# A change to a kernel

A Trainium2 kernel in raw Bass. Each change is traced through the code before it is run; then its result is given, and at the end why.

## The inputs

From the reference program:

~~~python
kernel_name = 'mk_cond_seq_d1_seqx_r4_96e6b1'
~~~

The reference program's inputs, by name, type and shape:

~~~text
x: float32 [8, 512, 256]
cond_1024: float32 [8, 256]
L0_cond_Wc: float32 [256, 1536]
L0_cond_bc: float32 [1536]
L0_cond_Wq: float32 [256, 256]
L0_cond_bq: float32 [256]
L0_cond_Wk: float32 [256, 256]
L0_cond_bk: float32 [256]
L0_cond_Wv: float32 [256, 256]
L0_cond_bv: float32 [256]
L0_cond_Wo: float32 [256, 256]
L0_cond_bo: float32 [256]
L0_cond_W1: float32 [256, 1024]
L0_cond_b1: float32 [1024]
L0_cond_W2: float32 [1024, 256]
L0_cond_b2: float32 [256]
~~~

## The kernel

This version passes the check below. Parts that the changes do not touch are left out, as marked.

~~~python
from contextlib import ExitStack
import concourse.bass as bass
from concourse import mybir
F32 = mybir.dt.float32
F32R = mybir.dt.float32r
BF16 = mybir.dt.bfloat16
ALU = mybir.AluOpType
ACT = mybir.ActivationFunctionType
AXX = mybir.AxisListType.X
NB, S, H = 8, 512, 256
NH, DH = 16, 16
MLP = 4 * H
P = 128
KC = H // P
TT = S // P
JT = MLP // P
NSLOT = 6
PART_AT = ((0, 1, 2), (2, 1, 0))
SLOT_RUNS = (((0, 0, 3), (3, 0, 2), (5, 0, 1)), ((0, 0, 3), (3, 1, 2), (5, 2, 1)))
MROW = NSLOT * DH
KROWS = MROW + 2
G = 4
NG = NH // G
STEPS = NG * TT
EPS = 1e-5
QK_BANKS = (4, 5, 2, 3)
C_BLOCKS = (1, 0) + (3,) * (STEPS - 4) + (4, 4)
TURN_BLOCKS, QK_BLOCKS, V_BLOCKS = (1, 1), (0, 1, 0, 1), (0, 1, 0, 1)
UP_BLOCKS, DOWN_BLOCKS = (1, 1, 1), (2, 2, 2, 2, 2, 0, 0, 0)
assert sum(map(sum, (C_BLOCKS, TURN_BLOCKS, QK_BLOCKS, V_BLOCKS, UP_BLOCKS, DOWN_BLOCKS))) == NH * TT
HALF, EXTRA = NH * TT // 2, 8
OLD_BLOCKS = (4,) * 6 + (0,) * (STEPS - 6)
NEW_BLOCKS = (0,) * 6 + (4,) * (STEPS - 6)
OLD_TURN = 5
assert HALF + EXTRA + sum(OLD_BLOCKS) == NH * TT and OLD_TURN < STEPS // 2
WO_AT, LN2_AT, TURN_AT = 2, 5, 5
HB, HR = 2, 3
SH1, SC1, G1, SH2, SC2, G2 = range(6)
def dit_block(nc, x, c, Wc, bc, Wq, bq, Wk, bk, Wv, bv, Wo, bo, W1, b1, W2, b2, out,
              c6_scr, parts_scr, y_scr, r_scr):
    with ExitStack() as ctx:
        def sb(name, shape, dt=F32):
            return ctx.enter_context(nc.sbuf_tensor(name, shape, dt))
        def sem(name):
            return ctx.enter_context(nc.semaphore(name))
        ps = ctx.enter_context(nc.psum_tensor("ps", [P, 8, 512], F32))
        wqkvo = [sb(f"wqkvo_{n}", [P, 4, KC, H], F32R) for n in ("hi", "lo")]
        w1 = [sb(f"w1_{n}", [P, KC, MLP], F32R) for n in ("hi", "lo")]
        w2 = [sb(f"w2_{n}", [P, JT, H], F32R) for n in ("hi", "lo")]
        bo_b = sb("bo_b", [P, H])
        b2_b = sb("b2_b", [P, H])
        bias_t = sb("bias_t", [P, 3 * KC + JT])
# ... lines 53 to 55 left out
        ident = sb("ident", [P, P])
        mhalf = sb("mhalf", [P, TT])
        warm = sb("warm", [P, 2])
        mod = sb("mod", [P, 12, NB])
        xa = sb("xa", [P, TT, H])
# ... lines 61 to 70 left out
        kst = [sb(f"kst{n}", [P, NH, S], BF16) for n in (0, 1)]
        stage = qst[1][:].rearrange("p h s -> p (h s)").bitcast(F32).rearrange("p (n f) -> p n f", n=2)
        mlp_stage = kst[1][:].rearrange("p h s -> p (h s)").bitcast(F32)
        vaug = [sb(f"vaug{n}", [P, TT, NH, 2 * DH]) for n in (0, 1)]
        wc_half = [vaug[0][:].rearrange("p t h d -> p (t h d)")[:, 0:6 * H],
                   qst[0][:].rearrange("p h s -> p (h s)").bitcast(F32)[:, 0:6 * H]]
# ... lines 77 to 82 left out
        yc = sb("yc", [P, KC, S])
# ... lines 84 to 94 left out
        hh = sb("hh", [P, HR, S], F32R)
        hl = sb("hl", [P, HR, S], F32R)
        osb = xn[1]
        c_loaded, wc_loaded, bc_loaded, bias_loaded = sem("c_loaded"), sem("wc_loaded"), sem("bc_loaded"), sem("bias_loaded")
        wqkvo_loaded, wmlp_loaded, w_split = sem("wqkvo_loaded"), sem("wmlp_loaded"), sem("w_split")
        c6_written, warm_set = sem("c6_written"), sem("warm_set")
        const_set, ident_set, prep_dve, prep_pe, prep_act = (
            sem("const_set"), sem("ident_set"), sem("prep_dve"), sem("prep_pe"), sem("prep_act"))
        xa_loaded = sem("xa_loaded")
        xd_loaded = sem("xd_loaded")
        ga_loaded = sem("ga_loaded")
# ... lines 106 to 118 left out
        parts_written = [sem(f"parts_written_{w}{m}") for w in "qk" for m in range(KC)]
# ... lines 120 to 156 left out
        def schedule(step, engine):
            for i in (-2, -1, 0, 1):
                step(i, i % 2)
            with engine.Fori(2, 5, 2) as i:
                step(i, 0)
                step(i + 1, 1)
            for i in (6, 7, 8):
                step(i, i % 2)
        def runs(i, lag):
            return not isinstance(i, int) or 0 <= i + lag < NB
        def later(i, lag, n):
            return not isinstance(i, int) or i + lag >= n
        def final(b):
            return isinstance(b, int) and b == NB - 1
        def z_of(n, b):
            return rb if n == 1 and final(b) else z[n]
        def zh_of(n, b):
            return zh[0] if final(b) else zh[n]
        def zl_of(n, b):
            return zl[0] if final(b) else zl[n]
        def xn_of(n, b):
            return xd if n == 1 and final(b) else xn[n]
        def x1_of(b):
            return xa if final(b) else x1
        def c_blocks(i, s):
            return (OLD_BLOCKS[s], NEW_BLOCKS[s]) if isinstance(i, int) and i == 0 else (0, C_BLOCKS[s])
        def tail_blocks(i):
            new = NEW_BLOCKS if isinstance(i, int) and i == 0 else C_BLOCKS
            return NH * TT - sum(map(sum, (new, TURN_BLOCKS, QK_BLOCKS, V_BLOCKS)))
        def early(i):
            return isinstance(i, int) and i < 0
        block = ctx.enter_context(nc.Block())
        @block.sync
        def _(sp):
            sp.dma_start(stage[0:NB, 1, 0:H], c).then_inc(c_loaded, 16)
            for k in range(KC):
                sp.dma_start(wc_half[k], Wc[k * P:(k + 1) * P, :]).then_inc(wc_loaded, 16)
            sp.dma_start(xa[:], x[0].rearrange("(t p) f -> p t f", p=P)).then_inc(xa_loaded, 16)
            sp.dma_start(stage[0:NB, 1, 256:256 + 6 * H], bc.rearrange("(o f) -> o f", o=1).broadcast_to([NB, 6 * H]))\
                .then_inc(bc_loaded, 16)
            for n, w in enumerate((Wq, Wk, Wv, Wo)):
                sp.dma_start(stage[:, 0, n * 512:(n + 1) * 512].rearrange("p (c f) -> p c f", c=KC),
                             w.rearrange("(c p) f -> p c f", p=P)).then_inc(wqkvo_loaded, 16)
            at = 0
            for b, rows in ((bq, KC), (bk, KC), (bv, KC), (b1, JT)):
                sp.dma_start(stage[at:at + rows, 1, 1792:1920], b.rearrange("(c p) -> c p", p=P)).then_inc(bias_loaded, 16)
                at += rows
            sp.dma_start(mlp_stage[:, 0:2048].rearrange("p (c f) -> p c f", c=KC), W1.rearrange("(c p) f -> p c f", p=P))\
                .then_inc(wmlp_loaded, 16)
            sp.dma_start(mlp_stage[:, 2048:4096].rearrange("p (c f) -> p c f", c=JT), W2.rearrange("(c p) f -> p c f", p=P))\
                .then_inc(wmlp_loaded, 16)
            for d, b in ((bo_b, bo), (b2_b, b2)):
                sp.dma_start(d[:], b.rearrange("(o f) -> o f", o=1).broadcast_to([P, H])).then_inc(wmlp_loaded, 16)
            sp.wait_ge(prep_dve, 4)
            sp.dma_start(c6_scr[:], stage[0:NB, 1, 256:256 + 6 * H]).then_inc(c6_written, 16)
            def step(i, par):
                if runs(i, 2) and later(i, 2, 1) and not early(i) or early(i) and not later(i, 2, 1):
                    b = i + 3 if early(i) else i + 2
                    sp.wait_ge(tp_done[0], b)
                    sp.dma_start(xa[:], x[bass.ds(b, 1)].rearrange("o (t p) f -> p (o t) f", p=P)).then_inc(xa_loaded, 16)
                if runs(i, 0):
                    if later(i, 0, 1):
# ... lines 219 to 225 left out
                def load_maxima(stack, first, last, loaded):
                    for n in range(2):
                        sp.dma_start(stack[MROW + n:MROW + n + 1, first:last, :], mrow[0:last - first, n, :]).then_inc(loaded, 16)
# ... lines 229 to 241 left out
                def write_parts(b, j):
                    sp.wait_ge(part_l, 4 * b + j + 1)
                    for slot, part, n in SLOT_RUNS[j // 2]:
                        sp.dma_start(parts_scr[j, slot:slot + n].rearrange("n p s -> p n s"), parts[:, j, part:part + n, :])\
                            .then_inc(parts_written[j], 16)
                def load_stack(b, w, m):
                    stk = (qst, kst)[w][par]
                    sp.wait_ge(parts_written[2 * w + m], 48 * b + 48)
                    sp.dma_start(stk[0:MROW, 8 * m:8 * m + 8, :], parts_scr[2 * w + m].rearrange("n (d h) s -> (n d) h s", d=DH))\
                        .then_inc(stack_loaded[m], 16)
# ... lines 252 to 263 left out
                if runs(i, 0):
                    sp.wait_ge(r_written, 16 * i + 16)
                    for k in range(KC):
                        sp.dma_start(rb[:, k, :], r_scr[8 * k:8 * k + 8].unsqueeze(1).broadcast_to([8, DH, S])).then_inc(rb_loaded, 16)
                if runs(i, 2):
                    if early(i) and later(i, 2, 1):
                        sp.wait_ge(c6_written, 16)
                        sp.wait_ge(prep_pe, 4)
                        sp.wait_ge(w_split, 2)
                    load_stack(i + 2, 0, 0)
                    load_stack(i + 2, 0, 1)
                    if early(i) and later(i, 2, 1):
                        sp.wait_ge(const_set, 6)
                    load_stack(i + 2, 1, 0)
                    load_stack(i + 2, 1, 1)
                if early(i) and runs(i, 1):
# ... lines 280 to 290 left out
        def _(pool):
            pool.memset(ident[:], 0.0).then_inc(ident_set, 1)
            pool.wait_ge(ident_set, 1)
            pool.affine_select(out=ident[:], in_=ident[:], compare_op=ALU.not_equal, fill=1.0, base=0,
                               pattern=[[-1, P]], channel_multiplier=1).then_inc(ident_set, 1)
            pool.memset(warm[:], 0.0).then_inc(warm_set, 1)
            pool.memset(mhalf[:], -0.5).then_inc(const_set, 1)
            pool.wait_ge(const_set, 1)
            pool.memset(kst[0][MROW:KROWS, :, :], -1.0).then_inc(const_set, 1)
            pool.wait_ge(const_set, 2)
            pool.memset(vaug[1][:, :, :, DH:], 1.0).then_inc(const_set, 1)
            pool.wait_ge(const_set, 3)
            def mlp_weights():
                pool.wait_ge(w_split, 4)
                pool.tensor_tensor(w1[1][:].rearrange("p c f -> p (c f)"), mlp_stage[:, 0:2048],
                                   w1[0][:].rearrange("p c f -> p (c f)").bitcast(F32), ALU.subtract).then_inc(const_set, 1)
                pool.tensor_tensor(w2[1][:].rearrange("p c f -> p (c f)"), mlp_stage[:, 2048:4096],
                                   w2[0][:].rearrange("p c f -> p (c f)").bitcast(F32), ALU.subtract).then_inc(const_set, 1)
                pool.wait_ge(const_set, 6)
                pool.memset(kst[1][MROW:KROWS, :, :], -1.0).then_inc(const_set, 1)
            def norm(n, b):
                pool.wait_ge(stat_done[n], 3 * b + 3)
                pool.tensor_tensor(rstd[n][:], vare[n][:], mhalf[:], ALU.pow).then_inc(rstd_done[n], 1)
            def z_lo(n, b):
                pool.wait_ge(zh_done[n], 2 * b + 2)
                pool.tensor_tensor(zl[n][:], z[n][:], zh[n][:].bitcast(F32), ALU.subtract).then_inc(zl_done[n], 1)
            def step(i, par):
                if runs(i, -1) and not final(i - 1):
                    norm(1, i - 1)
                if runs(i, 2) and later(i, 2, 2):
                    norm(0, i + 2)
                if early(i) and not later(i, 2, 1):
                    norm(0, 0)
                    pool.wait_ge(prep_pe, 2)
                    pool.memset(vaug[0][:, :, :, DH:], 1.0).then_inc(const_set, 1)
                    norm(0, 1)
                def add_b2():
                    pool.wait_ge(gm_loaded, 16 * i)
                    pool.wait_ge(yh_done, i)
                    pool.wait_ge(yl_done, i)
                    pool.tensor_tensor(gbias, gm[:], b2_b[:], ALU.mult).then_inc(gb2_done, 1)
                    pool.wait_ge(gb2_done, i)
                    pool.wait_ge(xn_done[1], i)
                    pool.tensor_tensor(x1_of(i - 1)[:], x1_of(i - 1)[:], gbias.unsqueeze(1).broadcast_to([P, TT, H]),
                                       ALU.add).then_inc(x1g_done, 1)
                if runs(i, -1) and not final(i - 1):
                    add_b2()
                if runs(i, 0):
                    pool.wait_ge(ga_loaded, 16 * i + 16)
                    if later(i, 0, 1):
                        pool.wait_ge(x1g_done, i)
                    pool.tensor_tensor(gbias, ga[:], bo_b[:], ALU.mult).then_inc(gbo_done, 1)
                    pool.wait_ge(gbo_done, i + 1)
                    pool.wait_ge(xd_loaded, 16 * i + 16)
                    pool.tensor_tensor(xd[:], xd[:], gbias.unsqueeze(1).broadcast_to([P, TT, H]), ALU.add).then_inc(xg_done, 1)
                if runs(i, 2):
                    b = i + 2
                    for j in range(4):
                        if j == 2 and runs(i, -1):
                            z_lo(1, i - 1)
                        pool.wait_ge(part_m, 4 * b + j + 1)
                        pool.tensor_tensor(parts[:, j, PART_AT[j // 2][2], :], rest[:, j % 2, :], parts[:, j, 1, :], ALU.subtract).then_inc(part_l, 1)
                    if early(i) and later(i, 2, 1):
                        mlp_weights()
                if runs(i, -1):
                    b = i - 1
                    for j in range(JT):
                        pool.wait_ge(hh_done, JT * b + j + 1)
                        pool.tensor_tensor(hl[:, j % HR, :], hb[:, j % HB, :], hh[:, j % HR, :].bitcast(F32), ALU.subtract).then_inc(hl_done, 1)
                        if final(i) and j == LN2_AT:
                            norm(1, i)
                        if final(b) and j == JT // 2:
                            add_b2()
            schedule(step, pool)
        @block.scalar
        def _(act):
            act.wait_ge(warm_set, 1)
            act.wait_ge(prep_pe, 1)
            act.activation(z[0][:, 0, 0:KC * NB], ps[:, 0, 0:KC * NB], ACT.Exp, scale=-1.0).then_inc(prep_act, 1)
            def load_table(func):
                act.activation(warm[:, 1:2], warm[:, 0:1], func)
            def modulate(n, b, banks, shift, scale):
                act.wait_ge(tp_done[n], b + 1)
                if n == 1 and later(b, 3, 3) and (not isinstance(b, int) or b + 3 < NB):
                    act.wait_ge(zl_done[0], b + 4)
                if n == 0 and later(b, -4, 0):
                    act.wait_ge(hl_done, JT * (b - 3))
                if n == 1 and final(b):
                    act.wait_ge(yn_done, NB)
                elif n == 1 and later(b, -1, 0):
                    act.wait_ge(hl_done, JT * b)
                if n == 0 and later(b, 0, 1):
                    act.wait_ge(zl_done[0], b)
                for k in range(KC):
                    act.activation(z_of(n, b)[:, k, :], ps[:, banks + k, :], ACT.Identity, bias=mod[:, 2 * shift + k, bass.ds(b, 1)],
                                   scale=mod[:, 2 * scale + k, bass.ds(b, 1)]).then_inc(z_done[n], 1)
            def evacuate_y(b, g):
                act.wait_ge(pv_done, STEPS * b + TT * g + TT)
                if g >= 2:
                    act.wait_ge(y_written[g % 2], 32 * b + 16)
                elif later(b, 0, 1):
                    act.wait_ge(yn_done, b)
                act.activation(ysb[:, g % 2, :], ps[:, 4 + g % 2, :], ACT.Copy).then_inc(y_evac, 1)
            def step(i, par):
                if runs(i, 0):
                    for j in range(4):
                        act.wait_ge(parts_written[j], 48 * (i + 2) if runs(i, 1) else 48 * NB)
                    for s in range(STEPS):
                        for p in range(2):
                            act.wait_ge(st_done, 32 * i + 2 * s + p + 1)
                            if s >= 2:
                                act.wait_ge(pv_done, STEPS * i + s - 1)
                            elif later(i, 0, 1):
                                act.wait_ge(pv_done, STEPS * i)
                            act.activation(prob[:, s % 2, 2 * p:2 * p + 2, :], ps[:, 2 * p:2 * p + 2, :], ACT.Exp,
                                           scale=1.0 / DH).then_inc(exp_done, 1)
                        if s >= 5 and s % TT == 1:
                            evacuate_y(i, s // TT - 1)
                if runs(i, 2):
                    if not later(i, 2, 1):
                        act.wait_ge(prep_dve, 7)
                    modulate(0, i + 2, 2, SH1, SC1)
                if runs(i, 0):
                    evacuate_y(i, NG - 1)
                if runs(i, -1) and not final(i - 1):
                    modulate(1, i - 1, 0, SH2, SC2)
                if runs(i, 2):
                    b = i + 2
                    for j in range(4):
                        act.wait_ge(qk_done, 4 * b + j + 1)
                        if later(i, 2, 1) and not runs(i, 0):
                            act.wait_ge(parts_written[j], 48 * b)
                        act.activation(parts[:, j, PART_AT[j // 2][0], :], ps[:, QK_BANKS[j], :], ACT.Identity,
                                       bias=bqk[:, j // 2, j % 2:j % 2 + 1]).then_inc(part_h, 1)
                    for n in range(2):
                        act.wait_ge(v_done, 2 * b + n + 1)
                        act.activation(vaug[par][:, 2 * n:2 * n + 2, :, 0:DH],
                                       ps[:, 4 + n, :].rearrange("p (t h d) -> p t h d", t=2, d=DH), ACT.Copy).then_inc(vaug_done, 1)
                if early(i) and not later(i, 2, 1):
                    act.wait_ge(wmlp_loaded, 64)
                    act.activation(w1[0][:].rearrange("p c f -> p (c f)"), mlp_stage[:, 0:2048], ACT.Copy).then_inc(w_split, 1)
                    act.activation(w2[0][:].rearrange("p c f -> p (c f)"), mlp_stage[:, 2048:4096], ACT.Copy).then_inc(w_split, 1)
                if runs(i, -1):
                    b = i - 1
                    if not final(b):
                        load_table(ACT.Gelu)
                    for j in range(JT):
                        act.wait_ge(w1_done, JT * b + j + 1)
                        if j >= HB or final(b):
                            act.wait_ge(hl_done, JT * b + j - HB + 1)
                        else:
                            act.wait_ge(zl_done[1], i)
                        act.activation(hb[:, j % HB, :], ps[:, 4 + j % 2, :], ACT.Gelu, bias=b1_t[:, j:j + 1]).then_inc(gelu_done, 1)
                    if runs(i, 1):
                        load_table(ACT.Exp)
                    if final(i):
                        modulate(1, i, 6, SH2, SC2)
            schedule(step, act)
        @block.tensor
        def _(pe):
            def three(out_, ah, al, bh, bl, start, stop=True):
                for n, (a, b) in enumerate(((ah, bh), (ah, bl), (al, bh))):
                    m = pe.matmul(out_, a, b, start=start and n == 0, stop=stop and n == 2, skip_group_check=True)
                return m
            pe.wait_ge(ident_set, 2)
            pe.wait_ge(c_loaded, 16)
            for k in range(KC):
                m = pe.transpose(ps[:, 0, k * NB:(k + 1) * NB], stage[0:NB, 1, k * P:(k + 1) * P], ident[0:NB, 0:NB])
            m.then_inc(prep_pe, 1)
            pe.wait_ge(prep_dve, 3)
            pe.wait_ge(wc_loaded, 16 * KC)
            for n in range(3):
                for k in range(KC):
                    m = pe.matmul(ps[0:NB, 1 + n, :], z[0][:, 1, k * NB:(k + 1) * NB], wc_half[k][:, n * 512:(n + 1) * 512],
                                  start=k == 0, stop=k == KC - 1)
            m.then_inc(prep_pe, 1)
            pe.wait_ge(prep_dve, 4)
            for n in range(12):
                m = pe.transpose(ps[:, 4, n * NB:(n + 1) * NB], stage[0:NB, 1, 256 + n * P:256 + (n + 1) * P], ident[0:NB, 0:NB])
            m.then_inc(prep_pe, 1)
            pe.wait_ge(bias_loaded, 64)
            nb = 3 * KC + JT
            pe.transpose(ps[:, 5, 0:nb], stage[0:nb, 1, 1792:1920], ident[0:nb, 0:nb]).then_inc(prep_pe, 1)
            def transposes(n, b, bank):
                pe.wait_ge(xn_done[n], b + 1)
                for k in range(KC):
                    for t in range(TT):
                        m = pe.transpose(ps[:, bank + k, t * P:(t + 1) * P], xn_of(n, b)[:, t, k * P:(k + 1) * P], ident[:])
                m.then_inc(tp_done[n], 1)
            block_at = [0]
            def scores(i, par, blocks, banks=(6, 7)):
                for _ in range(blocks if runs(i, 1) else 0):
                    n = block_at[0]
                    block_at[0] = (n + 1) % (NH * TT)
                    h, t = n // TT, n % TT
                    if n >= len(banks):
                        pe.wait_ge(max_done, 64 * (i + 1) + n - len(banks) + 1)
                    if t == 0 and h % 8 == 0:
                        pe.wait_ge(stack_loaded[h // 8], 32 * (i + 2))
                    if n == 0:
                        if later(i, 1, 1):
                            pe.wait_ge(mrow_done, 2 * (i + 1))
                    pe.matmul(ps[:, banks[n % len(banks)], :], qst[1 - par][0:MROW, h, t * P:(t + 1) * P], kst[1 - par][0:MROW, h, :],
                              start=True, stop=True).then_inc(s_done, 1)
# ... lines 495 to 514 left out
            def transposed_scores(b, par, s, p):
                g, kt = s // TT, s % TT
                for q in (2 * p, 2 * p + 1):
                    m = pe.matmul(ps[:, q, :], kst[par][0:KROWS, G * g + q, kt * P:(kt + 1) * P],
                                  qst[par][0:KROWS, G * g + q, :], start=True, stop=True)
                m.then_inc(st_done, 1)
            def first_transposed(b, par):
                if later(b, 0, 1):
                    pe.wait_ge(m_loaded, 32 * (b + 1))
                else:
                    pe.wait_ge(half_loaded, 32)
                pe.wait_ge(part_l, 4 * (b + 2) if runs(b, 1) else 4 * NB)
                if later(b, 0, 2):
                    pe.wait_ge(o_gated, b - 1)
                for p in range(2):
                    transposed_scores(b, par, 0, p)
            def step(i, par):
                has_b, has_c, has_a, has_mlp = runs(i, 1), runs(i, 0), runs(i, 2), runs(i, -1)
                others = (lambda n: 0) if early(i) else (lambda n: n)
                if has_c:
                    if not later(i, 0, 1):
                        pe.wait_ge(const_set, 7)
                        first_transposed(i, par)
                    pe.wait_ge(vaug_done, 2 * (i + 2) if has_b else 2 * NB)
                    for s in range(STEPS):
                        old, new = c_blocks(i, s)
                        def between(first, last):
                            scores(i - 1, 1 - par, min(last, old) - first)
                            scores(i, par, min(last, old + new) - max(first, old))
# ... lines 544 to 569 left out
                if has_a:
                    b = i + 2
                    if not later(i, 2, 1):
                        pe.wait_ge(w_split, 2)
                        pe.wait_ge(prep_dve, 7)
                    for w in range(2):
                        for m in range(2):
                            if w == 0 and has_c:
# ... lines 578 to 585 left out
                        for m in range(2):
                            for k in range(KC):
                                last = pe.matmul(ps[:, QK_BANKS[2 * w + m], :], wqkvo[0][:, w, k, m * P:(m + 1) * P], zl[0][:, k, :],
                                                 start=False, stop=k == KC - 1)
                            last.then_inc(qk_done, 1)
                            scores(i, par, others(QK_BLOCKS[2 * w + m]))
                    for t in range(TT):
                        if t % 2 == 0:
                            pe.wait_ge(rest_done, 4 * b + t // 2 + 1)
                        for k in range(KC):
# ... lines 596 to 598 left out
                        if t % 2:
                            m.then_inc(v_done, 1)
                        scores(i, par, others(V_BLOCKS[t]))
                else:
                    scores(i, par, others(sum(QK_BLOCKS + V_BLOCKS)))
                def wo_products(bank):
                    pe.wait_ge(yh_done, i + 1)
                    for t in range(TT):
                        f = slice(t * P, (t + 1) * P)
                        for k in range(KC):
                            for n in range(2):
                                pe.matmul(ps[:, bank + t // 2, (t % 2) * H:(t % 2 + 1) * H], yh[:, k, f], wqkvo[n][:, 3, k, :],
                                          start=k == 0 and n == 0 and t % 2 == 0, stop=False, skip_group_check=True)
                    if not final(i):
                        first_transposed(i + 1, 1 - par)
                    pe.wait_ge(yl_done, i + 1)
                    for t in range(TT):
                        f = slice(t * P, (t + 1) * P)
                        for k in range(KC):
                            m = pe.matmul(ps[:, bank + t // 2, (t % 2) * H:(t % 2 + 1) * H], yl[:, k, f], wqkvo[0][:, 3, k, :],
                                          start=False, stop=k == KC - 1, skip_group_check=True)
                        if t % 2:
                            m.then_inc(wo_done, 1)
# ... lines 622 to 683 left out
            schedule(step, pe)
        @block.vector
        def _(dve):
            dve.wait_ge(prep_act, 1)
            e = z[0][:, 0, 0:KC * NB]
            dve.tensor_scalar(e, e, 1.0, None, ALU.add).then_inc(prep_dve, 1)
            dve.wait_ge(prep_dve, 1)
            dve.reciprocal(z[0][:, 0, 64:64 + KC * NB], e).then_inc(prep_dve, 1)
            dve.wait_ge(prep_dve, 2)
            dve.tensor_tensor(z[0][:, 1, 0:KC * NB], ps[:, 0, 0:KC * NB], z[0][:, 0, 64:64 + KC * NB], ALU.mult).then_inc(prep_dve, 1)
            def statistics(n, b, src, t):
                if t == 0:
                    if later(b, 0, 1):
                        dve.wait_ge(xn_done[n], b)
                    if n == 1:
                        dve.wait_ge(x1_done, b + 1)
                    else:
                        dve.wait_ge(xa_loaded, 16 * (b + 1))
                m = dve.bn_stats(stats[n][:, t, :], src[:, t, :])
                if t == TT - 1:
                    m.then_inc(stat_done[n], 1)
            def variance(n, b):
                dve.wait_ge(stat_done[n], 3 * b + 1)
                dve.memset(vare[n][:], EPS)
                for t in range(TT):
                    m = dve.bn_aggr(mv[n][:, t, :], stats[n][:, t, :])
                m.then_inc(stat_done[n], 1)
                dve.wait_ge(stat_done[n], 3 * b + 2)
                dve.tensor_tensor(vare[n][:], mv[n][:, :, 1], vare[n][:], ALU.add).then_inc(stat_done[n], 1)
            def normalise(n, b, src, t):
                if t == 0:
                    dve.wait_ge(rstd_done[n], b + 1)
                    if n == 1 and later(b, 0, 1) and not final(b):
                        dve.wait_ge(out_written, 16 * b)
                    dve.wait_ge(stat_done[n], 3 * b + 3)
                m = dve.tensor_scalar(xn_of(n, b)[:, t, :], src[:, t, :], mv[n][:, t, 0:1], rstd[n][:, t:t + 1],
                                      ALU.subtract, ALU.mult)
                if t == TT - 1:
                    m.then_inc(xn_done[n], 1)
# ... lines 723 to 726 left out
                    variance(n, b)
                elif k > TT:
                    normalise(n, b, src, k - TT - 1)
            for t in range(TT):
                statistics(0, 0, xa, t)
            variance(0, 0)
            dve.wait_ge(prep_pe, 2)
            dve.wait_ge(bc_loaded, 16)
            c6 = stage[0:NB, 1, 256:256 + 6 * H]
            dve.tensor_tensor(c6, ps[0:NB, 1:4, :].rearrange("p n f -> p (n f)"), c6, ALU.add).then_inc(prep_dve, 1)
            for t in range(TT):
                normalise(0, 0, xa, t)
            dve.wait_ge(prep_pe, 3)
            dve.tensor_copy(mod[:].rearrange("p n b -> p (n b)"), ps[:, 4, 0:12 * NB]).then_inc(prep_dve, 1)
            dve.wait_ge(prep_dve, 5)
            for n in (SC1, SC2):
                m = dve.tensor_scalar(mod[:, 2 * n:2 * n + 2, :], mod[:, 2 * n:2 * n + 2, :], 1.0, None, ALU.add)
            m.then_inc(prep_dve, 1)
            dve.wait_ge(wqkvo_loaded, 64)
            dve.tensor_copy(wqkvo[0][:].rearrange("p n c f -> p (n c f)"), stage[:, 0, :]).then_inc(w_split, 1)
            dve.wait_ge(w_split, 1)
            dve.tensor_tensor(wqkvo[1][:].rearrange("p n c f -> p (n c f)"), stage[:, 0, :],
                              wqkvo[0][:].rearrange("p n c f -> p (n c f)").bitcast(F32), ALU.subtract).then_inc(w_split, 1)
            dve.wait_ge(prep_pe, 4)
            dve.tensor_copy(bias_t[:], ps[:, 5, 0:3 * KC + JT]).then_inc(prep_dve, 1)
            dve.wait_ge(prep_dve, 7)
            block_at = [0]
            def row_max(i, blocks, banks=(6, 7)):
                if not runs(i, 1):
                    return
                for _ in range(blocks):
                    n = block_at[0]
                    block_at[0] = (n + 1) % (NH * TT)
                    if n == 0 and later(i, 1, 1):
                        dve.wait_ge(mt_done, i + 1)
                    dve.wait_ge(s_done, 64 * (i + 1) + n + 1)
                    h, t = n // TT, n % TT
                    dve.tensor_reduce(mx[:, t, h:h + 1], ps[:, banks[n % len(banks)], :], AXX, ALU.max).then_inc(max_done, 1)
            def z_hi(n, b):
                for k in range(KC):
                    dve.wait_ge(z_done[n], 2 * b + k + 1)
                    dve.tensor_copy(zh_of(n, b)[:, k, :], z_of(n, b)[:, k, :]).then_inc(zh_done[n], 1)
            def z_lo(n, b):
                dve.wait_ge(zh_done[n], 2 * (b + 1))
                dve.tensor_tensor(zl_of(n, b)[:], z_of(n, b)[:], zh_of(n, b)[:].bitcast(F32), ALU.subtract).then_inc(zl_done[n], 1)
# ... lines 772 to 785 left out
            def step(i, par):
# ... lines 787 to 811 left out
                    for t in range(TT):
                        statistics(0, 1, xa, t)
                    variance(0, 1)
                row_max(i, others(TURN_BLOCKS[1]))
                if has_mlp and not final(i - 1):
                    z_hi(1, i - 1)
                    if not has_a:
# ... lines 819 to 829 left out
                for j in range(4):
# ... lines 831 to 834 left out
                    if j == 3 and has_c:
                        dve.wait_ge(den_loaded, 16 * (i + 1))
                        dve.reciprocal(rec, den).then_inc(rec_done, 1)
                    if j < 3:
                        row_max(i, others(QK_BLOCKS[j]))
                row_max(i, others(sum(V_BLOCKS[2:4])))
                if has_a and not later(i, 2, 1):
                    for t in range(TT):
                        normalise(0, 1, xa, t)
                def y_norm(part):
                    if part == 0:
                        dve.wait_ge(yc_loaded, 32 * (i + 1))
                        dve.wait_ge(rb_loaded, 32 * (i + 1))
                        dve.tensor_tensor(yc[:], yc[:], rb[:], ALU.mult).then_inc(yn_done, 1)
                    if part == 1:
                        dve.wait_ge(v_done, 2 * (i + 3) if has_a else 2 * NB)
                        dve.wait_ge(yn_done, i + 1)
                        for k in range(KC):
                            m = dve.tensor_scalar(yh[:, k, :], yc[:, k, :], bv_t[:, k:k + 1], None, ALU.add)
                        m.then_inc(yh_done, 1)
                    if part == 2:
                        dve.wait_ge(yh_done, i + 1)
                        for k in range(KC):
                            m = dve.scalar_tensor_tensor(out=yl[:, k, :], in0=yc[:, k, :], scalar=bv_t[:, k:k + 1],
                                                         in1=yh[:, k, :].bitcast(F32), op0=ALU.add, op1=ALU.subtract)
                        m.then_inc(yl_done, 1)
# ... lines 861 to 920 left out
_INS = ["x", "cond_1024"] + ["L0_cond_" + n for n in ("Wc", "bc", "Wq", "bq", "Wk", "bk", "Wv", "bv", "Wo", "bo", "W1", "b1", "W2", "b2")]
QK_FEATURES = tuple("L0_cond_" + n for n in ("Wq", "bq", "Wk", "bk"))
def kernel(**inputs):
# ... lines 924 to 929 left out
    for name in _INS:
# ... lines 931 to 935 left out
        args.append(nc.dram_tensor(f"in_{name}_dram", a.shape, _mybir.dt.from_np(a.dtype), kind="ExternalInput").ap())
    args.append(nc.dram_tensor("out_0_dram", (NB, S, H), _mybir.dt.float32, kind="ExternalOutput").ap())
    args.append(nc.dram_tensor("c6_scratch", (NB, 6 * H), _mybir.dt.float32).ap())
    args.append(nc.dram_tensor("parts_scratch", (2 * KC, NSLOT, P, S), _mybir.dt.bfloat16).ap())
    args.append(nc.dram_tensor("y_scratch", (NH, 2 * DH, S), _mybir.dt.float32).ap())
    args.append(nc.dram_tensor("r_scratch", (NH, S), _mybir.dt.float32).ap())
# ... lines 942 to 945 left out
~~~

## The check

Each version is built for the chip and then run in the instruction-level simulator with its race detector on. The run must end, and the outputs must be finite and agree with the reference within bounds. A version can fail by a data race, a semaphore race, a deadlock, NaN or inf, wrong values, a read of memory that it has not written, or a refusal by the build. The simulator fills memory that was never written with NaN and refuses most reads of bytes that still belong to an earlier tile.

## Change 1, to the kernel above

~~~diff
--- before.py
+++ after.py
@@ -24,6 +24,7 @@
 STEPS = NG * TT
 EPS = 1e-5
 QK_BANKS = (4, 5, 2, 3)
+MOD_BANKS = (1, 6, 7)
 C_BLOCKS = (1, 0) + (3,) * (STEPS - 4) + (4, 4)
 TURN_BLOCKS, QK_BLOCKS, V_BLOCKS = (1, 1), (0, 1, 0, 1), (0, 1, 0, 1)
 UP_BLOCKS, DOWN_BLOCKS = (1, 1, 1), (2, 2, 2, 2, 2, 0, 0, 0)
@@ -95,11 +96,15 @@
         hh = sb("hh", [P, HR, S], F32R)
         hl = sb("hl", [P, HR, S], F32R)
         osb = xn[1]
-        c_loaded, wc_loaded, bc_loaded, bias_loaded = sem("c_loaded"), sem("wc_loaded"), sem("bc_loaded"), sem("bias_loaded")
-        wqkvo_loaded, wmlp_loaded, w_split = sem("wqkvo_loaded"), sem("wmlp_loaded"), sem("w_split")
+        c_loaded, bc_loaded, bias_loaded = sem("c_loaded"), sem("bc_loaded"), sem("bias_loaded")
+        wc_loaded = [sem("wc_loaded_first"), sem("wc_loaded_rest")]
+        wqkvo_loaded, wmlp_loaded = [sem(f"wqkvo_loaded_{n}") for n in ("qk", "vo")], sem("wmlp_loaded")
+        w_split, mlp_split = sem("w_split"), sem("mlp_split")
         c6_written, warm_set = sem("c6_written"), sem("warm_set")
-        const_set, ident_set, prep_dve, prep_pe, prep_act = (
-            sem("const_set"), sem("ident_set"), sem("prep_dve"), sem("prep_pe"), sem("prep_act"))
+        const_set, ident_set, krows_set = sem("const_set"), sem("ident_set"), sem("krows_set")
+        c_turned, c_exp, silu_done = sem("c_turned"), sem("c_exp"), sem("silu_done")
+        c6_done, c6_added, mod_turned, mod_set = sem("c6_done"), sem("c6_added"), sem("mod_turned"), sem("mod_set")
+        bias_turned, bias_set = sem("bias_turned"), sem("bias_set")
         xa_loaded = sem("xa_loaded")
         xd_loaded = sem("xd_loaded")
         ga_loaded = sem("ga_loaded")
@@ -189,26 +194,33 @@
         @block.sync
         def _(sp):
             sp.dma_start(stage[0:NB, 1, 0:H], c).then_inc(c_loaded, 16)
+            sp.dma_start(xa[:], x[0].rearrange("(t p) f -> p t f", p=P)).then_inc(xa_loaded, 16)
             for k in range(KC):
-                sp.dma_start(wc_half[k], Wc[k * P:(k + 1) * P, :]).then_inc(wc_loaded, 16)
-            sp.dma_start(xa[:], x[0].rearrange("(t p) f -> p t f", p=P)).then_inc(xa_loaded, 16)
+                sp.dma_start(wc_half[k][:, 0:2 * H], Wc[k * P:(k + 1) * P, 0:2 * H]).then_inc(wc_loaded[0], 16)
             sp.dma_start(stage[0:NB, 1, 256:256 + 6 * H], bc.rearrange("(o f) -> o f", o=1).broadcast_to([NB, 6 * H]))\
                 .then_inc(bc_loaded, 16)
-            for n, w in enumerate((Wq, Wk, Wv, Wo)):
+            def qkvo_weights(n, w, loaded):
                 sp.dma_start(stage[:, 0, n * 512:(n + 1) * 512].rearrange("p (c f) -> p c f", c=KC),
-                             w.rearrange("(c p) f -> p c f", p=P)).then_inc(wqkvo_loaded, 16)
+                             w.rearrange("(c p) f -> p c f", p=P)).then_inc(loaded, 16)
+            qkvo_weights(0, Wq, wqkvo_loaded[0])
+            qkvo_weights(1, Wk, wqkvo_loaded[0])
             at = 0
             for b, rows in ((bq, KC), (bk, KC), (bv, KC), (b1, JT)):
                 sp.dma_start(stage[at:at + rows, 1, 1792:1920], b.rearrange("(c p) -> c p", p=P)).then_inc(bias_loaded, 16)
                 at += rows
+            for k in range(KC):
+                sp.dma_start(wc_half[k][:, 2 * H:], Wc[k * P:(k + 1) * P, 2 * H:]).then_inc(wc_loaded[1], 16)
+            qkvo_weights(2, Wv, wqkvo_loaded[1])
+            qkvo_weights(3, Wo, wqkvo_loaded[1])
             sp.dma_start(mlp_stage[:, 0:2048].rearrange("p (c f) -> p c f", c=KC), W1.rearrange("(c p) f -> p c f", p=P))\
                 .then_inc(wmlp_loaded, 16)
             sp.dma_start(mlp_stage[:, 2048:4096].rearrange("p (c f) -> p c f", c=JT), W2.rearrange("(c p) f -> p c f", p=P))\
                 .then_inc(wmlp_loaded, 16)
             for d, b in ((bo_b, bo), (b2_b, b2)):
                 sp.dma_start(d[:], b.rearrange("(o f) -> o f", o=1).broadcast_to([P, H])).then_inc(wmlp_loaded, 16)
-            sp.wait_ge(prep_dve, 4)
-            sp.dma_start(c6_scr[:], stage[0:NB, 1, 256:256 + 6 * H]).then_inc(c6_written, 16)
+            def modulation_rows():
+                sp.wait_ge(c6_added, 2)
+                sp.dma_start(c6_scr[:], stage[0:NB, 1, 256:256 + 6 * H]).then_inc(c6_written, 16)
             def step(i, par):
                 if runs(i, 2) and later(i, 2, 1) and not early(i) or early(i) and not later(i, 2, 1):
                     b = i + 3 if early(i) else i + 2
@@ -268,12 +280,16 @@
                 if runs(i, 2):
                     if early(i) and later(i, 2, 1):
                         sp.wait_ge(c6_written, 16)
-                        sp.wait_ge(prep_pe, 4)
-                        sp.wait_ge(w_split, 2)
+                        sp.wait_ge(mod_turned, 2)
+                        sp.wait_ge(bias_turned, 1)
+                        sp.wait_ge(w_split, 4)
+                    if early(i) and not later(i, 2, 1):
+                        modulation_rows()
+                        sp.wait_ge(c6_done, 2)
                     load_stack(i + 2, 0, 0)
                     load_stack(i + 2, 0, 1)
                     if early(i) and later(i, 2, 1):
-                        sp.wait_ge(const_set, 6)
+                        sp.wait_ge(const_set, 5)
                     load_stack(i + 2, 1, 0)
                     load_stack(i + 2, 1, 1)
                 if early(i) and runs(i, 1):
@@ -296,17 +312,15 @@
             pool.memset(warm[:], 0.0).then_inc(warm_set, 1)
             pool.memset(mhalf[:], -0.5).then_inc(const_set, 1)
             pool.wait_ge(const_set, 1)
-            pool.memset(kst[0][MROW:KROWS, :, :], -1.0).then_inc(const_set, 1)
+            pool.memset(vaug[1][:, :, :, DH:], 1.0).then_inc(const_set, 1)
             pool.wait_ge(const_set, 2)
-            pool.memset(vaug[1][:, :, :, DH:], 1.0).then_inc(const_set, 1)
-            pool.wait_ge(const_set, 3)
             def mlp_weights():
-                pool.wait_ge(w_split, 4)
+                pool.wait_ge(mlp_split, 2)
                 pool.tensor_tensor(w1[1][:].rearrange("p c f -> p (c f)"), mlp_stage[:, 0:2048],
                                    w1[0][:].rearrange("p c f -> p (c f)").bitcast(F32), ALU.subtract).then_inc(const_set, 1)
                 pool.tensor_tensor(w2[1][:].rearrange("p c f -> p (c f)"), mlp_stage[:, 2048:4096],
                                    w2[0][:].rearrange("p c f -> p (c f)").bitcast(F32), ALU.subtract).then_inc(const_set, 1)
-                pool.wait_ge(const_set, 6)
+                pool.wait_ge(const_set, 5)
                 pool.memset(kst[1][MROW:KROWS, :, :], -1.0).then_inc(const_set, 1)
             def norm(n, b):
                 pool.wait_ge(stat_done[n], 3 * b + 3)
@@ -321,8 +335,6 @@
                     norm(0, i + 2)
                 if early(i) and not later(i, 2, 1):
                     norm(0, 0)
-                    pool.wait_ge(prep_pe, 2)
-                    pool.memset(vaug[0][:, :, :, DH:], 1.0).then_inc(const_set, 1)
                     norm(0, 1)
                 def add_b2():
                     pool.wait_ge(gm_loaded, 16 * i)
@@ -352,6 +364,9 @@
                         pool.tensor_tensor(parts[:, j, PART_AT[j // 2][2], :], rest[:, j % 2, :], parts[:, j, 1, :], ALU.subtract).then_inc(part_l, 1)
                     if early(i) and later(i, 2, 1):
                         mlp_weights()
+                    elif early(i):
+                        pool.wait_ge(c6_done, 2)
+                        pool.memset(vaug[0][:, :, :, DH:], 1.0).then_inc(const_set, 1)
                 if runs(i, -1):
                     b = i - 1
                     for j in range(JT):
@@ -365,8 +380,11 @@
         @block.scalar
         def _(act):
             act.wait_ge(warm_set, 1)
-            act.wait_ge(prep_pe, 1)
-            act.activation(z[0][:, 0, 0:KC * NB], ps[:, 0, 0:KC * NB], ACT.Exp, scale=-1.0).then_inc(prep_act, 1)
+            act.wait_ge(c_turned, 1)
+            act.activation(z[0][:, 0, 0:KC * NB], ps[:, 0, 0:KC * NB], ACT.Exp, scale=-1.0).then_inc(c_exp, 1)
+            act.wait_ge(const_set, 1)
+            act.activation(kst[0][MROW:KROWS, :, :], mhalf[MROW:KROWS, 0:1].unsqueeze(2).broadcast_to([KROWS - MROW, NH, S]), ACT.Copy,
+                           scale=2.0).then_inc(krows_set, 1)
             def load_table(func):
                 act.activation(warm[:, 1:2], warm[:, 0:1], func)
             def modulate(n, b, banks, shift, scale):
@@ -408,7 +426,7 @@
                             evacuate_y(i, s // TT - 1)
                 if runs(i, 2):
                     if not later(i, 2, 1):
-                        act.wait_ge(prep_dve, 7)
+                        act.wait_ge(mod_set, 2)
                     modulate(0, i + 2, 2, SH1, SC1)
                 if runs(i, 0):
                     evacuate_y(i, NG - 1)
@@ -418,6 +436,8 @@
                     b = i + 2
                     for j in range(4):
                         act.wait_ge(qk_done, 4 * b + j + 1)
+                        if j == 0 and not later(i, 2, 1):
+                            act.wait_ge(bias_set, 1)
                         if later(i, 2, 1) and not runs(i, 0):
                             act.wait_ge(parts_written[j], 48 * b)
                         act.activation(parts[:, j, PART_AT[j // 2][0], :], ps[:, QK_BANKS[j], :], ACT.Identity,
@@ -428,8 +448,8 @@
                                        ps[:, 4 + n, :].rearrange("p (t h d) -> p t h d", t=2, d=DH), ACT.Copy).then_inc(vaug_done, 1)
                 if early(i) and not later(i, 2, 1):
                     act.wait_ge(wmlp_loaded, 64)
-                    act.activation(w1[0][:].rearrange("p c f -> p (c f)"), mlp_stage[:, 0:2048], ACT.Copy).then_inc(w_split, 1)
-                    act.activation(w2[0][:].rearrange("p c f -> p (c f)"), mlp_stage[:, 2048:4096], ACT.Copy).then_inc(w_split, 1)
+                    act.activation(w1[0][:].rearrange("p c f -> p (c f)"), mlp_stage[:, 0:2048], ACT.Copy).then_inc(mlp_split, 1)
+                    act.activation(w2[0][:].rearrange("p c f -> p (c f)"), mlp_stage[:, 2048:4096], ACT.Copy).then_inc(mlp_split, 1)
                 if runs(i, -1):
                     b = i - 1
                     if not final(b):
@@ -456,21 +476,25 @@
             pe.wait_ge(c_loaded, 16)
             for k in range(KC):
                 m = pe.transpose(ps[:, 0, k * NB:(k + 1) * NB], stage[0:NB, 1, k * P:(k + 1) * P], ident[0:NB, 0:NB])
-            m.then_inc(prep_pe, 1)
-            pe.wait_ge(prep_dve, 3)
-            pe.wait_ge(wc_loaded, 16 * KC)
-            for n in range(3):
-                for k in range(KC):
-                    m = pe.matmul(ps[0:NB, 1 + n, :], z[0][:, 1, k * NB:(k + 1) * NB], wc_half[k][:, n * 512:(n + 1) * 512],
-                                  start=k == 0, stop=k == KC - 1)
-            m.then_inc(prep_pe, 1)
-            pe.wait_ge(prep_dve, 4)
-            for n in range(12):
-                m = pe.transpose(ps[:, 4, n * NB:(n + 1) * NB], stage[0:NB, 1, 256 + n * P:256 + (n + 1) * P], ident[0:NB, 0:NB])
-            m.then_inc(prep_pe, 1)
+            m.then_inc(c_turned, 1)
+            def modulation(chunks):
+                pe.wait_ge(wc_loaded[min(chunks[0], 1)], 16 * KC)
+                for n in chunks:
+                    for k in range(KC):
+                        m = pe.matmul(ps[0:NB, MOD_BANKS[n], :], z[0][:, 1, 384 + k * NB:384 + (k + 1) * NB],
+                                      wc_half[k][:, n * 512:(n + 1) * 512], start=k == 0, stop=k == KC - 1)
+                m.then_inc(c6_done, 1)
+            def turn_modulation(turn, first, last):
+                pe.wait_ge(c6_added, turn)
+                for n in range(first, last):
+                    m = pe.transpose(ps[:, 0, 64 + n * NB:64 + (n + 1) * NB], stage[0:NB, 1, 256 + n * P:256 + (n + 1) * P], ident[0:NB, 0:NB])
+                m.then_inc(mod_turned, 1)
+            pe.wait_ge(silu_done, 3)
+            modulation((0,))
+            turn_modulation(1, 0, 4)
             pe.wait_ge(bias_loaded, 64)
             nb = 3 * KC + JT
-            pe.transpose(ps[:, 5, 0:nb], stage[0:nb, 1, 1792:1920], ident[0:nb, 0:nb]).then_inc(prep_pe, 1)
+            pe.transpose(ps[:, 0, 256:256 + nb], stage[0:nb, 1, 1792:1920], ident[0:nb, 0:nb]).then_inc(bias_turned, 1)
             def transposes(n, b, bank):
                 pe.wait_ge(xn_done[n], b + 1)
                 for k in range(KC):
@@ -533,7 +557,8 @@
                 others = (lambda n: 0) if early(i) else (lambda n: n)
                 if has_c:
                     if not later(i, 0, 1):
-                        pe.wait_ge(const_set, 7)
+                        pe.wait_ge(const_set, 6)
+                        pe.wait_ge(krows_set, 1)
                         first_transposed(i, par)
                     pe.wait_ge(vaug_done, 2 * (i + 2) if has_b else 2 * NB)
                     for s in range(STEPS):
@@ -571,7 +596,6 @@
                     b = i + 2
                     if not later(i, 2, 1):
                         pe.wait_ge(w_split, 2)
-                        pe.wait_ge(prep_dve, 7)
                     for w in range(2):
                         for m in range(2):
                             if w == 0 and has_c:
@@ -589,6 +613,9 @@
                                                  start=False, stop=k == KC - 1)
                             last.then_inc(qk_done, 1)
                             scores(i, par, others(QK_BLOCKS[2 * w + m]))
+                    if not later(i, 2, 1):
+                        modulation((1, 2))
+                        pe.wait_ge(w_split, 4)
                     for t in range(TT):
                         if t % 2 == 0:
                             pe.wait_ge(rest_done, 4 * b + t // 2 + 1)
@@ -599,6 +626,8 @@
                         if t % 2:
                             m.then_inc(v_done, 1)
                         scores(i, par, others(V_BLOCKS[t]))
+                    if not later(i, 2, 1):
+                        turn_modulation(2, 4, 12)
                 else:
                     scores(i, par, others(sum(QK_BLOCKS + V_BLOCKS)))
                 def wo_products(bank):
@@ -684,13 +713,13 @@
             schedule(step, pe)
         @block.vector
         def _(dve):
-            dve.wait_ge(prep_act, 1)
+            dve.wait_ge(c_exp, 1)
             e = z[0][:, 0, 0:KC * NB]
-            dve.tensor_scalar(e, e, 1.0, None, ALU.add).then_inc(prep_dve, 1)
-            dve.wait_ge(prep_dve, 1)
-            dve.reciprocal(z[0][:, 0, 64:64 + KC * NB], e).then_inc(prep_dve, 1)
-            dve.wait_ge(prep_dve, 2)
-            dve.tensor_tensor(z[0][:, 1, 0:KC * NB], ps[:, 0, 0:KC * NB], z[0][:, 0, 64:64 + KC * NB], ALU.mult).then_inc(prep_dve, 1)
+            dve.tensor_scalar(e, e, 1.0, None, ALU.add).then_inc(silu_done, 1)
+            dve.wait_ge(silu_done, 1)
+            dve.reciprocal(z[0][:, 0, 64:64 + KC * NB], e).then_inc(silu_done, 1)
+            dve.wait_ge(silu_done, 2)
+            dve.tensor_tensor(z[0][:, 1, 384:384 + KC * NB], ps[:, 0, 0:KC * NB], z[0][:, 0, 64:64 + KC * NB], ALU.mult).then_inc(silu_done, 1)
             def statistics(n, b, src, t):
                 if t == 0:
                     if later(b, 0, 1):
@@ -727,29 +756,35 @@
                     variance(n, b)
                 elif k > TT:
                     normalise(n, b, src, k - TT - 1)
+            def add_c6(turn, first, banks):
+                c6 = stage[0:NB, 1, 256 + first:256 + first + 512 * len(banks)]
+                dve.wait_ge(c6_done, turn)
+                dve.wait_ge(bc_loaded, 16)
+                dve.tensor_tensor(c6, ps[0:NB, banks[0]:banks[-1] + 1, :].rearrange("p n f -> p (n f)"), c6, ALU.add).then_inc(c6_added, 1)
+            def set_modulation(turn, first, last, scale):
+                dve.wait_ge(mod_turned, turn)
+                dve.tensor_copy(mod[:, first:last, :].rearrange("p n b -> p (n b)"), ps[:, 0, 64 + first * NB:64 + last * NB]).then_inc(mod_set, 1)
+                dve.wait_ge(mod_set, 2 * turn - 1)
+                dve.tensor_scalar(mod[:, 2 * scale:2 * scale + 2, :], mod[:, 2 * scale:2 * scale + 2, :], 1.0, None, ALU.add).then_inc(mod_set, 1)
+            def split_weights(turn):
+                w = slice(2 * turn, 2 * turn + 2)
+                src = stage[:, 0, 1024 * turn:1024 * turn + 1024]
+                dve.wait_ge(wqkvo_loaded[turn], 32)
+                dve.tensor_copy(wqkvo[0][:, w].rearrange("p n c f -> p (n c f)"), src).then_inc(w_split, 1)
+                dve.wait_ge(w_split, 2 * turn + 1)
+                dve.tensor_tensor(wqkvo[1][:, w].rearrange("p n c f -> p (n c f)"), src,
+                                  wqkvo[0][:, w].rearrange("p n c f -> p (n c f)").bitcast(F32), ALU.subtract).then_inc(w_split, 1)
             for t in range(TT):
                 statistics(0, 0, xa, t)
             variance(0, 0)
-            dve.wait_ge(prep_pe, 2)
-            dve.wait_ge(bc_loaded, 16)
-            c6 = stage[0:NB, 1, 256:256 + 6 * H]
-            dve.tensor_tensor(c6, ps[0:NB, 1:4, :].rearrange("p n f -> p (n f)"), c6, ALU.add).then_inc(prep_dve, 1)
+            add_c6(1, 0, (1,))
             for t in range(TT):
                 normalise(0, 0, xa, t)
-            dve.wait_ge(prep_pe, 3)
-            dve.tensor_copy(mod[:].rearrange("p n b -> p (n b)"), ps[:, 4, 0:12 * NB]).then_inc(prep_dve, 1)
-            dve.wait_ge(prep_dve, 5)
-            for n in (SC1, SC2):
-                m = dve.tensor_scalar(mod[:, 2 * n:2 * n + 2, :], mod[:, 2 * n:2 * n + 2, :], 1.0, None, ALU.add)
-            m.then_inc(prep_dve, 1)
-            dve.wait_ge(wqkvo_loaded, 64)
-            dve.tensor_copy(wqkvo[0][:].rearrange("p n c f -> p (n c f)"), stage[:, 0, :]).then_inc(w_split, 1)
-            dve.wait_ge(w_split, 1)
-            dve.tensor_tensor(wqkvo[1][:].rearrange("p n c f -> p (n c f)"), stage[:, 0, :],
-                              wqkvo[0][:].rearrange("p n c f -> p (n c f)").bitcast(F32), ALU.subtract).then_inc(w_split, 1)
-            dve.wait_ge(prep_pe, 4)
-            dve.tensor_copy(bias_t[:], ps[:, 5, 0:3 * KC + JT]).then_inc(prep_dve, 1)
-            dve.wait_ge(prep_dve, 7)
+            set_modulation(1, 0, 4, SC1)
+            split_weights(0)
+            dve.wait_ge(bias_turned, 1)
+            dve.tensor_copy(bias_t[:], ps[:, 0, 256:256 + 3 * KC + JT]).then_inc(bias_set, 1)
+            dve.wait_ge(bias_set, 1)
             block_at = [0]
             def row_max(i, blocks, banks=(6, 7)):
                 if not runs(i, 1):
@@ -812,6 +847,7 @@
                     for t in range(TT):
                         statistics(0, 1, xa, t)
                     variance(0, 1)
+                    split_weights(1)
                 row_max(i, others(TURN_BLOCKS[1]))
                 if has_mlp and not final(i - 1):
                     z_hi(1, i - 1)
@@ -839,8 +875,10 @@
                         row_max(i, others(QK_BLOCKS[j]))
                 row_max(i, others(sum(V_BLOCKS[2:4])))
                 if has_a and not later(i, 2, 1):
+                    add_c6(2, 512, (6, 7))
                     for t in range(TT):
                         normalise(0, 1, xa, t)
+                    set_modulation(2, 4, 12, SC2)
                 def y_norm(part):
                     if part == 0:
                         dve.wait_ge(yc_loaded, 32 * (i + 1))
~~~

### Trace

1. The diff, hunk by hunk.
- `MOD_BANKS = (1, 6, 7)` is new.
- The `prep_*` semaphores are split into named ones, and `wc_loaded` and `wqkvo_loaded` become lists.
- SP loads the first 512 columns of Wc first and the rest later. The c6 store moves into step -2, and the stack loads get new waits.
- Pool drops the `kst[0]` row memset and moves the `vaug[0]` memset behind `c6_done` 2. `const_set` totals shift down by one.
- ACT writes `kst[0][96:98]` from `mhalf` and waits `mod_set` 2 and `bias_set` 1.
- PE runs modulation chunk 0 in the prologue. Chunks 1 and 2 run in step -2 between the QK and V products. Transposes go to bank 0 at columns 64.. and 256...
- DVE puts the silu result at `z[0][:, 1, 384:400]`. It splits the c6 add, the mod copy and the weight split in two.

2. `const_set` count. Pool gives mhalf 1, vaug[1] 2, vaug[0] 3 (step -2), w1 4, w2 5 (step -1), kst[1] rows 6. SP waits 5 before loading `kst[1]`, so both reads of `mlp_stage` are over. `pool.wait_ge(const_set, 5)` precedes the last memset and PE waits 6. The numbers agree.

3. Is the new ACT operand legal? `mhalf[96:98, 0:1].unsqueeze(2).broadcast_to([2, 16, 512])` is an SBUF read at partition 96 with zero steps along the free dims, and the output has the same shape in bf16. Copy with scale 2.0 gives -0.5 * 2 = -1. `act.wait_ge(const_set, 1)` orders the mhalf write, and PE's `krows_set` 1 orders the reader.

4. Wc halves live in `vaug[0]` and `qst[0]`, and chunks 1 and 2 now read them late. Can anything overwrite them first? Pool waits `c6_done` 2. SP waits `c6_done` 2 before `load_stack(0, 0, 0)`. ACT writes `vaug[0]` after `v_done`, whose matmuls follow `modulation((1, 2))` on PE, and matmuls complete in order. Wc survives.

5. Does the stationary operand survive as well? DVE writes `z[0][:, 1, 384:384 + KC * NB]`, columns 384 to 399 of chunk 1, with `silu_done` reaching 3. PE's first use follows `pe.wait_ge(silu_done, 3)` and reads `z[0][:, 1, 384 + k * NB:...]` for chunk 0. That read is good.
The next writer is ACT's `modulate(0, 0, ...)` in step -2: `act.activation(z_of(n, b)[:, k, :], ps[:, banks + k, :], ...)`. `z_of(0, 0)` returns `z[0]`, since n is 0. The source is a 512-column bank, so the output is all 512 columns, for k = 0 and 1. With k = 1 it covers columns 384 to 399.

6. Which comes first, that write or the second use? ACT needs only `mod_set` 2 and `tp_done[0]` 1, neither of which depends on chunks 1 and 2. PE in step -2 issues the QK products first, whose low part reads `zl[0][:, k, :]`. `zl[0]` is computed from `z[0]` and `zh[0]` after `zh_done` 2, and `zh` comes from `z_hi`, which waits `z_done`. Only after those products comes `modulation((1, 2))`. Hence the chain z_done, zh_done, zl, QK matmul, modulation puts ACT's write before PE's read. The exact PE waits before the QK products are left out, but the passing QK products need complete z values. So chunks 1 and 2 multiply Wc by modulated, normalised x at tokens 384 to 399 instead of silu(c). No line saves the silu elsewhere or writes it again.

7. What do chunks 1 and 2 feed? c6 columns 512 to 1535, which are G1, SH2, SC2 and G2. `add_c6(2, 512, (6, 7))` adds the bias, `turn_modulation(2, 4, 12)` and `set_modulation(2, 4, 12, SC2)` fill mod 4 to 11, and `modulation_rows` stores the same rows for the gates. All eight batches take wrong gates and a wrong MLP shift and scale. Everything stays finite: the operand is ordinary normalised data. The reference differs far beyond rounding.

8. PSUM bank 0. PE raises `mod_turned` 1, then after `bias_loaded` 64 transposes into `ps[:, 0, 256:270]`. DVE meanwhile copies `ps[:, 0, 64:96]`. Does anything order these? No wait sits between them on `mod_set`. The columns are disjoint, but the Trainium skill's PSUM page says two engines in one bank and quadrant at once collide whichever bytes they touch. Overlap depends on when the bias DMAs landed and on the semaphore delay. The PE write is a 14-column transpose that may be over before DVE starts, so this is a possible fault and not a certain one. The earlier layout used banks 4 and 5 for the two.

9. Banks 1, 6 and 7. DVE reads bank 1 after `c6_done` 1. It reads 6 and 7 after `c6_done` 2, and PE then waits `c6_added` 2 before its next transpose. These are ordered.

10. Mod halves. Turn 1 copies 0:4 and adds 1 to 2:4 after `mod_set` 1. Turn 2 copies 4:12 and adds 1 to 8:10 after `mod_set` 3. ACT's `modulate(0, 1)` reads only 0:4, disjoint from turn 2's writes.

11. Weight split. Turn 0 waits 32 on its own semaphore, then `w_split` 1; turn 1 waits `w_split` 3. PE waits 2 before QK and 4 before V. Turn 1 needs `variance(0, 1)`, hence xa for batch 1, which SP issues at `tp_done[0]` 1. That does not need V, so no cycle forms there. `stage` is overwritten only after `w_split` 4, `mod_turned` 2, `bias_turned` 1 and `c6_written` 16.

12. Deadlock through `c6_added` 2? SP waits for it in step -2; DVE reaches it after its four part passes, and PE needs only QK inputs to raise `c6_done` 2. SP's part writes lie partly in left-out lines, and the printed waits show no cycle.

13. Weighing. The overwritten silu operand is certain on every schedule and is ordered by semaphores, so it should surface as finite wrong outputs and not as a race. The bank 0 sharing could be reported earlier as a conflict, but only if the two short accesses overlap or the detector judges whole banks. The forecast is wrong values, with the race as the alternative.

Verdict before the run: it gives wrong values (chance of passing: 5 in 100).

### Result

The version failed with a data race.

~~~text
PsumBankConflict: PSUM bank conflict (core 0): DVE READ(ps) and the earlier PE WRITE(ps) both use PSUM bank 0, partitions 0-31, and nothing orders them: the earlier instruction is PE instruction #9 and engine DVE is only synchronized with PE instructions through #8.
Prior Instruction I-2260 :  PE Matmult wait:S[bias_loaded]>=64 out=[dt.float32@ps_set+256:[[4096, 128], [1, 14]]] in=[dt.float32@ident_set:[[128, 14], [1, 14]], dt.float32@qst1_set+3840:[[4096, 14], [1, 128]]] start_tensor_calc=True stop_tensor_calc=True is_transpose=True tile_size=(32, 128) tile_position=(0, 0)  update:S[bias_turned]++1
Current Instruction I-6289 : DVE TensorCopy wait:S[mod_turned]>=1 out=[dt.float32@mod_set:[[96, 128], [1, 32]]] in=[dt.float32@ps_set+64:[[4096, 128], [1, 32]]]  update:S[mod_set]++1
~~~

## Trying a fix

Step 8 found it: the bias transpose, PE #9, writes bank 0 while DVE, synchronized through #8, copies `mod`. PE needs `mod_set` 1 first. Steps 5 and 6 hold too: silu needs a home until `c6_done` 2; `stage[:, 1, 1920:1936]` is free until qst[1] loads.

~~~diff
--- before.py
+++ after.py
@@ -482,5 +482,5 @@
                 for n in chunks:
                     for k in range(KC):
-                        m = pe.matmul(ps[0:NB, MOD_BANKS[n], :], z[0][:, 1, 384 + k * NB:384 + (k + 1) * NB],
+                        m = pe.matmul(ps[0:NB, MOD_BANKS[n], :], stage[:, 1, 1920 + k * NB:1920 + (k + 1) * NB],
                                       wc_half[k][:, n * 512:(n + 1) * 512], start=k == 0, stop=k == KC - 1)
                 m.then_inc(c6_done, 1)
@@ -494,4 +494,5 @@
             turn_modulation(1, 0, 4)
             pe.wait_ge(bias_loaded, 64)
+            pe.wait_ge(mod_set, 1)
             nb = 3 * KC + JT
             pe.transpose(ps[:, 0, 256:256 + nb], stage[0:nb, 1, 1792:1920], ident[0:nb, 0:nb]).then_inc(bias_turned, 1)
@@ -720,5 +721,5 @@
             dve.reciprocal(z[0][:, 0, 64:64 + KC * NB], e).then_inc(silu_done, 1)
             dve.wait_ge(silu_done, 2)
-            dve.tensor_tensor(z[0][:, 1, 384:384 + KC * NB], ps[:, 0, 0:KC * NB], z[0][:, 0, 64:64 + KC * NB], ALU.mult).then_inc(silu_done, 1)
+            dve.tensor_tensor(stage[:, 1, 1920:1920 + KC * NB], ps[:, 0, 0:KC * NB], z[0][:, 0, 64:64 + KC * NB], ALU.mult).then_inc(silu_done, 1)
             def statistics(n, b, src, t):
                 if t == 0:
~~~

The wait puts the DVE copy before the bias transpose, and that copy needs only `mod_turned` 1, so no cycle arises. The silu columns lie past the bias rows; SP reloads qst[1] only after `mod_turned` 2, hence after both late products. The risk is another conflict on bank 0, 1, 6 or 7 in left-out lines, or an unseen early user of qst[1]. A pass is likelier than not. Chance of passing: 77 in 100.

The patched version passed the check.

The check reports no conflict and no wrong value in the patched version; it was not run on a chip. The patch cures the bank conflict and the overwritten silu operand, though the new wait and the move of silu were not tested apart. `mod_set` 1 gives up the overlap of DVE's copy with the bias transpose; a separate bank for the bias would keep it. "needs only `mod_turned` 1" is false: in DVE's order the copy also follows `normalise(0, 0, ...)`, which waits `rstd_done[0]` 1. Pool raises that without the bias transpose, so there is still no cycle. That the silu columns are free rests partly on left-out lines.

## Why change 1 failed

The Trainium skill's PSUM page gives the rule: two engines in one bank and quadrant at once collide, disjoint columns included. A semaphore must therefore order each such pair. Before the change the modulation rows used bank 4 and the bias used bank 5, so the pair shared no bank. On a chip the harm comes when the two overlap in time, which nothing prevents; that is not run.

The trace in hindsight. Step 8 found the pair and its missing wait, then played it down: "a possible fault and not a certain one". The check's race detector asks whether a semaphore orders the two, not whether the short accesses overlap in time. Step 13 allowed that the detector might judge whole banks, yet still ranked the clobbered silu operand first, although the bank 0 pair runs in the prologue, before the second use of that operand in step -2.

Step 12 says that PE needs only QK inputs to raise `c6_done` 2, which is false: `modulation((1, 2))` also waits `wc_loaded[1]` 32. SP issues those loads in its prologue, so this adds no cycle.

Steps 5 to 7 hold by the code, but the failing run stopped earlier, so the wrong values they predict were not seen. The patched version does not have that fault, since the silu result sits in `stage[:, 1, 1920:1936]`.

To carry over. When a change packs several small PSUM results into one bank, list every access of each engine to that bank. Require that semaphores, directly or through a chain, order each pair that lies on two engines and shares a quadrant, disjoint columns included. Expect this check to report an unordered pair in one bank and quadrant as a race, however short the accesses are.
